# A change to a kernel

A Trainium2 kernel in Tile for eight cores. Each change is traced through the code before it is run; then its result is given, and at the end why.

## The inputs

From the reference program:

~~~python
kernel_name = 'mk_prb_d1_jaxref_r8_249ffe'
~~~

The reference program's inputs, by name, type and shape, before any split over the cores:

~~~text
L0_attn_u: bfloat16 [2, 2048, 128]
L0_attn_in_proj_w: bfloat16 [642, 128]
L0_attn_conv_w: bfloat16 [384, 1, 4]
L0_attn_conv_b: bfloat16 [384]
L0_attn_dt_bias: bfloat16 [2]
L0_attn_A_log: bfloat16 [2]
L0_attn_D_param: bfloat16 [2]
L0_attn_norm_w: bfloat16 [256]
L0_attn_out_proj_w: bfloat16 [128, 256]
L0_ffn_gate_w: bfloat16 [8, 128]
L0_ffn_w1: bfloat16 [8, 341, 128]
L0_ffn_w2: bfloat16 [8, 341, 128]
L0_ffn_w3: bfloat16 [8, 128, 341]
~~~

## The kernel

This version passes the check below.

~~~python
import contextlib
import numpy as np
import concourse.bass as bass
from concourse import mybir
BF = mybir.dt.bfloat16
F32 = mybir.dt.float32
ACT = mybir.ActivationFunctionType
ALU = mybir.AluOpType
ALL = ("core_a", "core_b", "hbm")
GROUPS = [list(range(8))]
M3 = (113, 113, 115)
BUFS = {"m": 2, "h1": 2, "h2": 2, "acc0": 1, "acc1": 1}
def input_shard_spec():
    return {
        "L0_ffn_w1": (ALL, None, None),
        "L0_ffn_w2": (ALL, None, None),
        "L0_ffn_w3": (ALL, None, None),
    }
def core_table():
    t = np.zeros((8, 128, 8), np.float32)
    for r in range(8):
        j = r % 4
        t[r, :, 0] = 1.0 if j > 0 else 0.0
        t[r, :, 1] = 1.0 if j > 0 else 0.0
        t[r, :, 2] = 1.0 if j > 1 else 0.0
        t[r, :, 3] = 1.0 if j > 2 else 0.0
        t[r, :, 4] = 1.0 - t[r, :, 2]
        t[r, :, 5] = 1.0 - t[r, :, 3]
    return t
def kernel(tc, ins, outs):
    nc = tc.nc
    pe, dve, act, pool, sp = nc.tensor, nc.vector, nc.scalar, nc.gpsimd, nc.sync
    u = ins["L0_attn_u"].rearrange("b l d -> (b l) d")
    ins = {k: (v[tuple(slice(None) for _ in v.shape)]) for k, v in ins.items()}
    win = ins["L0_attn_in_proj_w"]
    pid = nc.partition_id()
    table = nc.inline_tensor(core_table(), name="core_table")
    AP = bass.AP
    with (
        tc.sbuf_pool(name="sb", bufs=1) as sb,
        tc.sbuf_pool(name="rot", bufs=3) as rot,
        tc.psum_pool(name="ps", bufs=1) as ps,
        contextlib.ExitStack() as stack,
    ):
        walls = [sb.tile([128, 8, 2 * m + 128], BF, name=f"wall{j}") for j, m in enumerate(M3)]
        sall = sb.tile([128, 8, 130], BF, name="sall")
        bigs = [sb.tile([128, 8, 256], BF, name=f"big{h}") for h in range(2)]
        cc = stack.enter_context(tc.collective(replica_groups=GROUPS, shared_outs=[t[:] for t in (*walls, sall, *bigs)], sems=6))
        ET = mybir.EngineType
        stack.enter_context(tc.manual_schedule(engines={ET.Activation, ET.Pool, ET.PE, ET.DVE}))
        incs = []
        def send(k, dst, src):
            incs.append(cc.remote_dma_broadcast_einops(dst[:], src, remote_sem=cc.sems[k], repeat="R p f -> S p R f"))
        def arrived(k, dst):
            cc.wait_inc(cc.sems[k], incs[k], acquire=[dst[:]])
        def bank(name, tag="m"):
            return ps.tile([128, 512], F32, name=name, tag=tag, bufs=BUFS[tag])
        def bankb(name, tag="m"):
            return ps.tile([128, 1024], BF, name=name, tag=tag, bufs=BUFS[tag])
        def bcast_row(ap1d, n):
            return ap1d.unsqueeze(0).broadcast_to([128, n])
        alog = sb.tile([128, 2], BF, name="alog")
        act.dma_start(out=alog[:], in_=bcast_row(ins["L0_attn_A_log"], 2))
        wx = sb.tile([128, 3, 128], BF, name="wx")
        act.dma_start(out=wx[:], in_=win[256:640, :].rearrange("(p j) c -> p j c", j=3))
        cw = sb.tile([128, 3, 4], BF, name="cw")
        act.dma_start(out=cw[:], in_=ins["L0_attn_conv_w"].rearrange("(p j) o k -> p j (o k)", j=3))
        us = sb.tile([128, 5, 128], BF, name="us")
        pool.memset(us[:, 4, :], 0.0)
        onesb = sb.tile([128, 512], BF, name="onesb")
        dve.memset(onesb[:], 1.0)
        sp.dma_start(out=us[:, 0:4, :].rearrange("p (h j) c -> p h (j c)", h=2), in_=u[bass.ds(pid * 512, 512), :].rearrange("(h p j) c -> p h (j c)", h=2, j=2))
        sp.dma_start(out=us[0:3, 4, :], in_=u[bass.ds(((pid + 7) % 8) * 512 + 509, 3), :])
        tab = sb.tile([128, 8], F32, name="tab")
        sp.dma_start(out=tab[:], in_=table[bass.ds(pid, 1), :, :].rearrange("o p k -> p (o k)"))
        dg = sb.tile([10, 128], BF, name="dg")
        pool.dma_start(out=dg[0:2, :], in_=win[640:642, :])
        pool.dma_start(out=dg[2:10, :], in_=ins["L0_ffn_gate_w"][:, :])
        wz = sb.tile([128, 2, 128], BF, name="wz")
        sp.dma_start(out=wz[:], in_=win[0:256, :].rearrange("(p j) c -> p j c", j=2))
        w1n = sb.tile([115, 3, 128], BF, name="w1n")
        w2n = sb.tile([115, 3, 128], BF, name="w2n")
        w3n = sb.tile([128, 341], BF, name="w3n")
        for dst, src in ((w1n, ins["L0_ffn_w1"]), (w2n, ins["L0_ffn_w2"])):
            win3 = AP(tensor=src.tensor, offset=src.offset, ap=[[128, 115], [113 * 128, 3], [1, 128]])
            sp.dma_start(out=dst[:], in_=win3)
        sp.dma_start(out=w3n[:], in_=ins["L0_ffn_w3"][0, :, :])
        dtb = sb.tile([1, 2], BF, name="dtb")
        sp.dma_start(out=dtb[:], in_=ins["L0_attn_dt_bias"].unsqueeze(0))
        cbr = sb.tile([1, 384], BF, name="cbr")
        sp.dma_start(out=cbr[:], in_=ins["L0_attn_conv_b"].unsqueeze(0))
        dpar = sb.tile([128, 2], BF, name="dpar")
        sp.dma_start(out=dpar[:], in_=bcast_row(ins["L0_attn_D_param"], 2))
        cbc = sb.tile([128, 1], BF, name="cbc")
        for h in range(2):
            sp.dma_start(out=cbc[h * 64:(h + 1) * 64, :], in_=ins["L0_attn_conv_b"][320:384].unsqueeze(1))
        wo = sb.tile([128, 256], BF, name="wo")
        sp.dma_start(out=wo[:], in_=ins["L0_attn_out_proj_w"][:, :])
        nw = sb.tile([128, 2], BF, name="nw")
        sp.dma_start(out=nw[:], in_=ins["L0_attn_norm_w"].rearrange("(h p) -> p h", p=128))
        onesf = sb.tile([128, 128], F32, name="onesf")
        dve.memset(onesf[:], 1.0)
        epst = sb.tile([128, 1], F32, name="epst")
        dve.memset(epst[:], 1e-5)
        identb = sb.tile([128, 128], BF, name="identb")
        pool.affine_select(out=identb[:], in_=onesb[:, 0:128], pattern=[[1, 128]], compare_op=ALU.is_equal, fill=0.0, base=0, channel_multiplier=-1)
        wk = sb.tile([128, 3, 4, 128], BF, name="wk")
        def scale_taps(eng, j):
            eng.tensor_tensor(out=wk[:, j], in0=wx[:, j, :].unsqueeze(1).broadcast_to([128, 4, 128]), in1=cw[:, j, :].unsqueeze(2).broadcast_to([128, 4, 128]), op=ALU.mult)
        identf = sb.tile([128, 128], F32, name="identf")
        pool.affine_select(out=identf[:], in_=onesf[:], pattern=[[1, 128]], compare_op=ALU.is_equal, fill=0.0, base=0, channel_multiplier=-1)
        scale_taps(pool, 1)
        scale_taps(pool, 2)
        upf = sb.tile([128, 128], F32, name="upf")
        pool.affine_select(out=upf[:], in_=onesf[:], pattern=[[1, 128]], compare_op=ALU.is_ge, fill=0.0, base=0, channel_multiplier=-1)
        wss = [sb.tile([128, 2 * m + 128], BF, name=f"ws{j}") for j, m in enumerate(M3)]
        for j, m in enumerate(M3):
            pool.memset(wss[j][96:128, 2 * m:2 * m + 128], 0.0)
        warm = bank("warm")
        def warmup(n):
            for _ in range(n):
                pe.matmul(warm[:], lhsT=onesb[:, 0:128], rhs=onesb[:], start=True, stop=True)
        warmup(7)
        aneg = sb.tile([128, 2], F32, name="aneg")
        act.activation(out=aneg[:], in_=alog[:], func=ACT.Exp)
        st6 = sb.tile([128, 5, 6], F32, name="st6")
        mv = sb.tile([128, 5, 2], F32, name="mv")
        for i in range(5):
            dve.bn_stats(st6[:, i, :], us[:, i, :])
            dve.bn_aggr(mv[:, i, :], st6[:, i, :])
        rstd = sb.tile([128, 5], F32, name="rstd")
        act.activation(out=rstd[:], in_=mv[:, :, 1], func=ACT.Sqrt, bias=epst[:])
        dve.tensor_scalar(out=aneg[:], in0=aneg[:], scalar1=-1.0, scalar2=None, op0=ALU.mult)
        dve.reciprocal(out=rstd[:], in_=rstd[:])
        dve.tensor_tensor(out=rstd[:, 4:5], in0=rstd[:, 4:5], in1=tab[:, 0:1], op=ALU.mult)
        xn = sb.tile([128, 5, 128], BF, name="xn")
        for i in (4, 0, 1, 2, 3):
            dve.tensor_scalar(out=xn[:, i, :], in0=us[:, i, :], scalar1=mv[:, i, 0:1], scalar2=rstd[:, i:i + 1], op0=ALU.subtract, op1=ALU.mult)
        scale_taps(dve, 0)
        ptu = bankb("ptu")
        for i in range(4):
            pe.transpose(ptu[:, i * 128:(i + 1) * 128], us[:, i, :], identb[:])
        ptz = bankb("ptz", "acc0")
        wzT = sb.tile([128, 256], BF, name="wzT")
        dgT = sb.tile([128, 10], BF, name="dgT")
        for j in range(2):
            pe.transpose(ptz[:, j * 128:(j + 1) * 128], wz[:, j, :], identb[:])
        pe.transpose(ptz[:, 256:266], dg[:, :], identb[0:10, 0:10])
        act.copy(dgT[:], ptz[:, 256:266])
        uT = sb.tile([128, 512], BF, name="uT")
        act.copy(uT[:], ptu[:, 0:512])
        warmup(3)
        ptx = bankb("ptx", "h2")
        pe.transpose(ptx[:, 512:516], xn[0:4, 4, :], identb[0:4, 0:4])
        for i in range(4):
            pe.transpose(ptx[:, i * 128:(i + 1) * 128], xn[:, i, :], identb[:])
        xT = sb.tile([128, 516], BF, name="xT")
        def xpart(eng, h):
            o = xT[:, 4 + h * 256:260 + h * 256].rearrange("c (p j) -> c j p", j=2)
            i = ptx[:, h * 256:(h + 1) * 256].rearrange("c (j p) -> c j p", j=2)
            act.copy(o, i) if eng is act else eng.tensor_copy(o, i)
        dve.tensor_copy(xT[:, 1:4], ptx[:, 512:515])
        xpart(dve, 0)
        xpart(act, 1)
        wT = sb.tile([128, 4, 384], BF, name="wT")
        for hf in range(2):
            pt = bankb("ptw", "h1")
            for kk in range(2):
                for j in range(3):
                    o = kk * 384 + j * 128
                    pe.transpose(pt[:, o:o + 128], wk[:, j, hf * 2 + kk, :], identb[:])
            o = wT[:, hf * 2:hf * 2 + 2, :].rearrange("c k (p j) -> c k j p", j=3)
            i = pt[:, 0:768].rearrange("c (k j p) -> c k j p", k=2, j=3)
            if hf:
                act.copy(o, i)
            else:
                dve.tensor_copy(o, i)
        pdt = bank("pdt", "acc1")
        pdv = pdt[:, 0:8].rearrange("p (i h) -> p i h", h=2)
        pe.matmul(pdv, lhsT=onesb[0:1, 0:128], rhs=dtb[:].unsqueeze(1).broadcast_to([1, 4, 2]), start=True, stop=False, skip_group_check=True)
        for i in range(4):
            pe.matmul(pdv[:, i, :], lhsT=xT[:, 4 + i * 128:132 + i * 128], rhs=dgT[:, 0:2], start=False, stop=True, skip_group_check=True)
        dt = sb.tile([128, 2, 4], F32, name="dt")
        act.activation(out=dt[:], in_=pdv.rearrange("p i h -> p h i"), func=ACT.Softplus)
        dtA = sb.tile([128, 2, 4], F32, name="dtA")
        dve.tensor_tensor(out=dtA[:], in0=dt[:], in1=aneg[:].unsqueeze(2).broadcast_to([128, 2, 4]), op=ALU.mult)
        pxs = {}
        def conv_xb(i):
            px = pxs[i] = bank("px", "h1" if i < 2 else "h2")
            for k in range(4):
                pe.matmul(px[:, 0:320], lhsT=xT[:, i * 128 + k + 1:i * 128 + k + 129], rhs=wT[:, k, 0:320], start=(k == 0), stop=False)
            pe.matmul(px[:, 0:320], lhsT=onesb[0:1, 0:128], rhs=cbr[:, 0:320], start=False, stop=True)
        for j in range(3):
            m = M3[j]
            pt = ps.tile([128, 384], BF, name=f"ptf{j}", tag="m", bufs=2)
            pe.transpose(pt[:, 0:m], w1n[0:m, j, :], identb[0:m, 0:m])
            pe.transpose(pt[:, 128:128 + m], w2n[0:m, j, :], identb[0:m, 0:m])
            pe.transpose(pt[0:m, 256:384], w3n[:, j * 113:j * 113 + m], identb[:])
            if j == 0:
                conv_xb(0)
            src = pt[:, 0:256].rearrange("p (a b) -> p a b", a=2)[:, :, 0:m]
            dve.tensor_copy(wss[j][:, 0:2 * m].rearrange("p (a b) -> p a b", a=2), src)
            dve.tensor_copy(wss[j][0:m, 2 * m:2 * m + 128], pt[0:m, 256:384])
            send(j, walls[j], wss[j][:])
        pcum = bank("pcum", "acc1")
        pe.matmul(pcum[:, 0:8], lhsT=upf[:], rhs=dtA[:].rearrange("p h i -> p (h i)"), start=True, stop=True)
        cum = sb.tile([128, 2, 4], F32, name="cum")
        dve.tensor_copy(cum[:], pcum[:, 0:8].rearrange("p (h i) -> p h i", h=2))
        pg = bank("pg", "acc1")
        pgv = pg[:, 0:32].rearrange("p (i e) -> p i e", i=4)
        for i in range(4):
            pe.matmul(pgv[:, i, :], lhsT=uT[:, i * 128:(i + 1) * 128], rhs=dgT[:, 2:10], start=True, stop=True)
        pe.matmul(pg[:, 32:40], lhsT=onesb[:, 0:128], rhs=dgT[:, 2:10], start=True, stop=True)
        gs = sb.tile([128, 8], F32, name="gs")
        dve.tensor_copy(gs[:], pg[:, 32:40])
        lg = sb.tile([128, 4, 8], F32, name="lg")
        dve.tensor_tensor(out=lg[:], in0=gs[:].unsqueeze(1).broadcast_to([128, 4, 8]), in1=mv[:, 0:4, 0].unsqueeze(2).broadcast_to([128, 4, 8]), op=ALU.mult)
        dve.tensor_tensor(out=lg[:], in0=pgv, in1=lg[:], op=ALU.subtract)
        dve.tensor_tensor(out=lg[:], in0=lg[:], in1=rstd[:, 0:4].unsqueeze(2).broadcast_to([128, 4, 8]), op=ALU.mult)
        m8 = sb.tile([128, 4, 8], F32, name="m8")
        for i in range(4):
            dve.max(out=m8[:, i, :], in_=lg[:, i, :])
        ed = sb.tile([128, 4], F32, name="ed")
        dve.tensor_tensor(out=ed[:], in0=m8[:, :, 1], in1=m8[:, :, 0], op=ALU.subtract)
        act.activation(out=ed[:], in_=ed[:], func=ACT.Exp)
        L = sb.tile([128, 2, 4, 128], BF, name="L")
        Ld = sb.tile([128, 2, 4, 128], BF, name="Ld")
        Ec = sb.tile([128, 4, 128], F32, name="Ec")
        for h in range(2):
            pr = bank("pr")
            prv = pr[:].rearrange("p (i t) -> p i t", i=4)
            for i in range(4):
                pe.matmul(prv[:, i, :], lhsT=cum[:, h, i:i + 1].broadcast_to([128, 128]), rhs=identf[:], start=True, stop=True)
            ag = rot.tile([128, 4, 128], F32, name="ag", tag="ag", bufs=2)
            dve.tensor_tensor(out=ag[:], in0=prv, in1=cum[:, h, :].unsqueeze(2).broadcast_to([128, 4, 128]), op=ALU.subtract)
            act.activation(out=Ec[h * 64:(h + 1) * 64], in_=prv[h * 64:(h + 1) * 64], func=ACT.Exp)
            act.activation(out=L[:, h], in_=ag[:], func=ACT.Exp)
        iota = sb.tile([128, 8], F32, name="iota")
        pool.iota(iota[:], pattern=[[1, 8]], base=0, channel_multiplier=0, allow_small_or_imprecise_dtypes=True)
        c2w = sb.tile([128, 4, 2, 64], BF, name="c2w")
        for a in range(2):
            pool.tensor_copy(c2w[:, :, a, :], wT[:, :, 320:384])
        cbf = sb.tile([128, 1], F32, name="cbf")
        pool.tensor_copy(cbf[:], cbc[:])
        DI = sb.tile([128, 2, 128], BF, name="DI")
        for h in range(2):
            pool.tensor_tensor(out=DI[:, h, :], in0=identb[:], in1=dpar[:, h:h + 1].broadcast_to([128, 128]), op=ALU.mult)
        nw16 = sb.tile([128, 2], F32, name="nw16")
        pool.tensor_scalar(out=nw16[:], in0=nw[:], scalar1=16.0, scalar2=None, op0=ALU.mult)
        for h in range(2):
            pool.affine_select(out=L[:, h], in_=L[:, h], pattern=[[0, 4], [1, 128]], compare_op=ALU.is_ge, fill=0.0, base=0, channel_multiplier=-1)
            pool.tensor_tensor(out=Ld[:, h], in0=L[:, h], in1=dt[:, h, :].unsqueeze(2).broadcast_to([128, 4, 128]), op=ALU.mult)
        arrived(0, walls[0])
        ix = sb.tile([128, 4, 8], mybir.dt.uint32, name="ix")
        for i in range(4):
            dve.max_index(out=ix[:, i, :], in_max=m8[:, i, :], in_values=lg[:, i, :])
        ixf = sb.tile([128, 4, 2], F32, name="ixf")
        dve.tensor_copy(ixf[:], ix[:, :, 0:2])
        oh = sb.tile([128, 2, 4, 8], F32, name="oh")
        for k in range(2):
            dve.tensor_tensor(out=oh[:, k], in0=iota[:].unsqueeze(1).broadcast_to([128, 4, 8]), in1=ixf[:, :, k].unsqueeze(2).broadcast_to([128, 4, 8]), op=ALU.is_equal)
        tw = sb.tile([128, 2, 4], F32, name="tw")
        dve.tensor_scalar(out=tw[:, 1], in0=ed[:], scalar1=1.0, scalar2=None, op0=ALU.add)
        dve.reciprocal(out=tw[:, 0], in_=tw[:, 1])
        dve.tensor_tensor(out=tw[:, 1], in0=ed[:], in1=tw[:, 0], op=ALU.mult)
        for k in range(2):
            dve.tensor_tensor(out=oh[:, k], in0=oh[:, k], in1=tw[:, k].unsqueeze(2).broadcast_to([128, 4, 8]), op=ALU.mult)
        route = sb.tile([128, 4, 8], BF, name="route")
        dve.tensor_tensor(out=route[:], in0=oh[:, 0], in1=oh[:, 1], op=ALU.add)
        conv_xb(1)
        ptr = bankb("ptr")
        for i in range(4):
            pe.transpose(ptr[0:8, i * 128:(i + 1) * 128], route[:, i, :], identb[:])
        rT = sb.tile([8, 512], BF, name="rT")
        for h in range(2):
            dve.tensor_copy(rT[:, h * 256:(h + 1) * 256].rearrange("c (p j) -> c j p", j=2), ptr[0:8, h * 256:(h + 1) * 256].rearrange("c (j p) -> c j p", j=2))
        Rb = sb.tile([128, 8, 512], BF, name="Rb")
        for e in range(8):
            sp.dma_start(out=Rb[:, e, :], in_=rT[e:e + 1, :].unsqueeze(1).broadcast_to([1, 128, 512]))
        conv_xb(2)
        conv_xb(3)
        pc = bank("pc", "acc1")
        for k in range(4):
            pe.matmul(pc[:], lhsT=c2w[:, k].rearrange("p a b -> p (a b)"), rhs=xT[:, k + 1:k + 513], start=(k == 0), stop=(k == 3))
        act.copy(wzT[:].rearrange("c (p j) -> c j p", j=2), ptz[:, 0:256].rearrange("c (j p) -> c j p", j=2))
        xB = sb.tile([128, 4, 320], BF, name="xB")
        for i in range(4):
            act.activation(out=xB[:, i, :], in_=pxs[i][:, 0:320], func=ACT.Silu)
        C2 = sb.tile([128, 512], BF, name="C2")
        act.activation(out=C2[:], in_=pc[:], func=ACT.Silu, bias=cbf[:])
        sz = sb.tile([128, 2, 512], BF, name="sz")
        def gate_z(h):
            pz = bank("pz")
            pe.matmul(pz[:], lhsT=wzT[:, h * 128:(h + 1) * 128], rhs=xT[:, 4:516], start=True, stop=True)
            act.activation(out=sz[:, h, :], in_=pz[:], func=ACT.Silu)
        xrT = sb.tile([128, 8, 512], BF, name="xrT")
        units = [(hf, j, q) for hf in range(2) for j in range(3) for q in range(4)]
        accs = [None, None]
        live = {}
        def first(n):
            hf, j, q = units[n]
            m, wv = M3[j], walls[j]
            p1 = bank("p1", "h1")
            for e2 in range(2):
                pe.matmul(p1[0:m, e2 * 256:(e2 + 1) * 256], lhsT=wv[:, 2 * q + e2, 0:m], rhs=xT[:, 4 + hf * 256:260 + hf * 256], start=True, stop=True)
            s1 = rot.tile([128, 512], BF, name="s1", tag="s1", bufs=6)
            act.activation(out=s1[0:m, :], in_=p1[0:m, :], func=ACT.Silu)
            live[n] = s1
        def second(n):
            hf, j, q = units[n]
            m, wv = M3[j], walls[j]
            p2 = bank("p2", "h2")
            for e2 in range(2):
                pe.matmul(p2[0:m, e2 * 256:(e2 + 1) * 256], lhsT=wv[:, 2 * q + e2, m:2 * m], rhs=xrT[:, 2 * q + e2, hf * 256:(hf + 1) * 256], start=True, stop=True)
            a = rot.tile([128, 512], BF, name="a", tag="a", bufs=4)
            dve.tensor_tensor(out=a[0:m, :], in0=live[n][0:m, :], in1=p2[0:m, :], op=ALU.mult)
            live[n] = a
        def third(n):
            hf, j, q = units[n]
            m, wv = M3[j], walls[j]
            if accs[hf] is None:
                accs[hf] = ps.tile([128, 2, 128], F32, name="acc", tag=f"acc{hf}", bufs=1)
            av = live.pop(n)[:].rearrange("p (e t j) -> p e j t", e=2, j=2)
            for e2 in range(2):
                for jj in range(2):
                    pe.matmul(accs[hf][:, jj, :], lhsT=av[0:m, e2, jj, :], rhs=wv[0:m, 2 * q + e2, 2 * m:2 * m + 128],
                              start=(j == 0 and q == 0 and e2 == 0 and jj == 0), stop=(j == 2 and q == 3 and e2 == 1), skip_group_check=True)
        o = outs[0].rearrange("b l d -> (b l) d").rearrange("(r h p j) c -> h p r (j c)", r=8, h=2, j=2)
        def finish_half(hf):
            res = sb.tile([128, 2, 128], BF, name=f"res{hf}")
            dve.tensor_tensor(out=res[:], in0=t1[:, 2 * hf:2 * hf + 2], in1=accs[hf][:], op=ALU.add)
            send(4 + hf, bigs[hf], res[:].rearrange("p j c -> p (j c)"))
        def store_half(hf):
            arrived(4 + hf, bigs[hf])
            for q in range(2):
                sp.dma_start(out=o[hf][:, 4 * q:4 * q + 4, :], in_=bigs[hf][:, 4 * q:4 * q + 4, :])
        BT = sb.tile([64, 512], BF, name="BT")
        Bw = sb.tile([128, 4, 2, 64], BF, name="Bw")
        Mt = sb.tile([128, 2, 4, 128], BF, name="Mt")
        R = sb.tile([128, 3, 128], F32, name="R")
        pay = sb.tile([128, 130], BF, name="pay")
        pp = sb.tile([128, 3], F32, name="pp")
        CE = sb.tile([128, 512], BF, name="CE")
        sel = sb.tile([128, 3, 130], BF, name="sel")
        cf = sb.tile([128, 4], F32, name="cf")
        sin = sb.tile([128, 128], F32, name="sin")
        stot = sb.tile([128, 4, 128], BF, name="stot")
        yg = sb.tile([128, 2, 512], BF, name="yg")
        sq = sb.tile([128, 2, 512], BF, name="sq")
        woT = sb.tile([128, 2, 128], BF, name="woT")
        rr = sb.tile([128, 4], F32, name="rr")
        rsx = sb.tile([128, 4], F32, name="rsx")
        rsg = sb.tile([128, 4], mybir.dt.int32, name="rsg")
        rst = sb.tile([128, 4], F32, name="rst")
        t1 = sb.tile([128, 4, 128], F32, name="t1")
        held = {}
        def bt():
            ptb = bankb("ptb")
            for i in range(4):
                pe.transpose(ptb[0:64, i * 128:(i + 1) * 128], xB[:, i, 256:320], identb[:])
            dve.tensor_copy(BT[:], ptb[0:64, 0:512])
        def weighted_b():
            for h in range(2):
                pool.tensor_tensor(out=Bw[:, :, h, :], in0=xB[:, :, 256:320], in1=Ld[:, h, :, 127].unsqueeze(2).broadcast_to([128, 4, 64]), op=ALU.mult)
        def decays():
            dve.tensor_copy(pp[:, 0:1], Ec[:, 0, 127:128])
            for i in range(1, 3):
                dve.tensor_tensor(out=pp[:, i:i + 1], in0=pp[:, i - 1:i], in1=Ec[:, i, 127:128], op=ALU.mult)
            dve.tensor_tensor(out=pay[:, 128:130].bitcast(F32), in0=pp[:, 2:3], in1=Ec[:, 3, 127:128], op=ALU.mult)
        def states():
            psS = bank("psS")
            for i in range(4):
                for h in range(2):
                    pe.matmul(psS[h * 64:(h + 1) * 64, i * 128:(i + 1) * 128], lhsT=Bw[:, i, h, :], rhs=xB[:, i, h * 128:(h + 1) * 128], start=True, stop=True)
            dve.tensor_copy(R[:, 0, :], psS[:, 0:128])
            for i in range(1, 4):
                dst = R[:, i, :] if i < 3 else pay[:, 0:128]
                dve.scalar_tensor_tensor(out=dst, in0=R[:, i - 1, :], scalar=Ec[:, i, 127:128], in1=psS[:, i * 128:(i + 1) * 128], op0=ALU.mult, op1=ALU.add)
            send(3, sall, pay[:])
        def gram():
            pgm = held["pgm"] = bank("pgm")
            for i in range(4):
                pe.matmul(pgm[:, i * 128:(i + 1) * 128], lhsT=BT[:, i * 128:(i + 1) * 128], rhs=C2[0:64, i * 128:(i + 1) * 128], start=True, stop=True)
        def mix(h):
            dve.tensor_tensor(out=Mt[:, h], in0=Ld[:, h], in1=held["pgm"][:].rearrange("p (i t) -> p i t", i=4), op=ALU.mult)
            pool.tensor_tensor(out=Mt[:, h], in0=Mt[:, h], in1=DI[:, h, :].unsqueeze(1).broadcast_to([128, 4, 128]), op=ALU.add)
        def carry_in():
            arrived(3, sall)
            dve.tensor_copy(sel[:], sall[:, bass.ds((pid // 4) * 4, 3), :])
            selD = sel[:, :, 128:130].bitcast(F32)
            dve.tensor_scalar(out=cf[:, 3:4], in0=selD[:, 1, :], scalar1=tab[:, 2:3], scalar2=tab[:, 4:5], op0=ALU.mult, op1=ALU.add)
            dve.tensor_scalar(out=cf[:, 2:3], in0=selD[:, 2, :], scalar1=tab[:, 3:4], scalar2=tab[:, 5:6], op0=ALU.mult, op1=ALU.add)
            dve.tensor_scalar(out=cf[:, 1:2], in0=cf[:, 2:3], scalar1=tab[:, 2:3], scalar2=None, op0=ALU.mult)
            dve.tensor_scalar(out=cf[:, 0:1], in0=cf[:, 2:3], scalar1=cf[:, 3:4], scalar2=tab[:, 1:2], op0=ALU.mult, op1=ALU.mult)
        def carry_mix():
            dve.tensor_scalar(out=sin[:], in0=sel[:, 0, 0:128], scalar1=cf[:, 0:1], scalar2=None, op0=ALU.mult)
            dve.scalar_tensor_tensor(out=sin[:], in0=sel[:, 1, 0:128], scalar=cf[:, 1:2], in1=sin[:], op0=ALU.mult, op1=ALU.add)
            dve.scalar_tensor_tensor(out=sin[:], in0=sel[:, 2, 0:128], scalar=tab[:, 3:4], in1=sin[:], op0=ALU.mult, op1=ALU.add)
        def chunk_states():
            dve.tensor_copy(stot[:, 0, :], sin[:])
            for i in range(1, 4):
                dve.scalar_tensor_tensor(out=stot[:, i, :], in0=sin[:], scalar=pp[:, i - 1:i], in1=R[:, i - 1, :], op0=ALU.mult, op1=ALU.add)
        def outputs(h):
            py = bank("py")
            hs = slice(h * 64, (h + 1) * 64)
            for i in range(4):
                d = py[:, i * 128:(i + 1) * 128]
                pe.matmul(d, lhsT=xB[:, i, h * 128:(h + 1) * 128], rhs=Mt[:, h, i, :], start=True, stop=False)
                pe.matmul(d, lhsT=stot[hs, i, :], rhs=CE[hs, i * 128:(i + 1) * 128], start=False, stop=True)
            dve.tensor_tensor(out=yg[:, h, :], in0=py[:], in1=sz[:, h, :], op=ALU.mult)
            pool.tensor_tensor(out=sq[:, h, :], in0=yg[:, h, :], in1=yg[:, h, :], op=ALU.mult)
        def out_weights():
            pto = bankb("pto")
            for h in range(2):
                pe.transpose(pto[:, h * 128:(h + 1) * 128], wo[:, h * 128:(h + 1) * 128], identb[:])
            for h in range(2):
                dve.tensor_scalar(out=woT[:, h, :], in0=pto[:, h * 128:(h + 1) * 128], scalar1=nw16[:, h:h + 1], scalar2=None, op0=ALU.mult)
        def square_sums():
            pss = held["pss"] = bank("pss")
            sqv = sq[:].rearrange("p h (q t j) -> p h q j t", q=2, j=2)
            for i in range(4):
                for h in range(2):
                    pe.matmul(pss[:, i:i + 1], lhsT=sqv[:, h, i // 2, i % 2, :], rhs=onesb[:, 0:1], start=(h == 0), stop=(h == 1))
            dve.tensor_scalar(out=rsx[:], in0=pss[:, 0:4], scalar1=256e-5, scalar2=None, op0=ALU.add)
            dve.tensor_scalar(out=rsg[:], in0=rsx[:].bitcast(mybir.dt.int32), scalar1=1, scalar2=None, op0=ALU.logical_shift_right)
            dve.tensor_scalar(out=rr[:].bitcast(mybir.dt.int32), in0=rsg[:], scalar1=-1.0, scalar2=float(0x5F3759DF), op0=ALU.mult, op1=ALU.add)
        def newton(k):
            if k == 0:
                dve.tensor_tensor(out=rst[:], in0=rr[:], in1=rr[:], op=ALU.mult)
            elif k == 1:
                dve.scalar_tensor_tensor(out=rst[:], in0=rst[:], scalar=-0.5, in1=rsx[:], op0=ALU.mult, op1=ALU.mult)
            else:
                dve.scalar_tensor_tensor(out=rr[:], in0=rst[:], scalar=1.5, in1=rr[:], op0=ALU.add, op1=ALU.mult)
        def project():
            pm = held["pm"] = bank("pm")
            ygv = yg[:].rearrange("p h (q t j) -> p h q j t", q=2, j=2)
            for i in range(4):
                for h in range(2):
                    pe.matmul(pm[:, i * 128:(i + 1) * 128], lhsT=ygv[:, h, i // 2, i % 2, :], rhs=woT[:, h, :], start=(h == 0), stop=(h == 1))
        def residual(hf):
            for i in range(2 * hf, 2 * hf + 2):
                dve.scalar_tensor_tensor(out=t1[:, i, :], in0=held["pm"][:, i * 128:(i + 1) * 128], scalar=rr[:, i:i + 1], in1=us[:, i, :], op0=ALU.mult, op1=ALU.add)
        def scaled(*es):
            for e in es:
                dve.tensor_tensor(out=xrT[:, e, :], in0=xT[:, 4:516], in1=Rb[:, e, :], op=ALU.mult)
        weighted_b()
        gate_z(0)
        bt()
        gate_z(1)
        decays()
        states()
        gram()
        mix(0)
        first(0)
        scaled(0, 1)
        first(1)
        mix(1)
        pool.tensor_tensor(out=CE[:], in0=C2[:], in1=Ec[:].rearrange("p i t -> p (i t)"), op=ALU.mult)
        first(2)
        scaled(2, 3)
        second(0)
        first(3)
        scaled(4, 5)
        second(1)
        scaled(6, 7)
        arrived(1, walls[1])
        arrived(2, walls[2])
        plan = {
            2: [out_weights],
            3: [carry_in],
            4: [carry_mix],
            5: [chunk_states],
            6: [lambda: outputs(0)],
            7: [lambda: outputs(1)],
            9: [square_sums, project],
            15: [lambda: residual(0), lambda: finish_half(0)],
            16: [lambda: residual(1)],
            19: [lambda: store_half(0)],
        }
        for i in range(9):
            plan.setdefault(10 + i // 2, []).append(lambda i=i: newton(i % 3))
        AHEAD = 4
        for n in range(24):
            if n + AHEAD < 24:
                first(n + AHEAD)
            third(n)
            for f in plan.get(n, ()):
                f()
            if n + 2 < 24:
                second(n + 2)
        finish_half(1)
        store_half(1)
~~~

## The check

Each version is built for the chip and then run in the instruction-level simulator with its race detector on. The run must end, and the outputs must be finite and agree with the reference within bounds. A version can fail by a data race, a semaphore race, a deadlock, NaN or inf, wrong values, a read of memory that it has not written, or a refusal by the build. The simulator fills memory that was never written with NaN and refuses most reads of bytes that still belong to an earlier tile. Tile gives a tile its slot at its first write; tiles of one tag take their slots in the order in which the code first writes them, while other ready work may be reordered; a deadlock over slots is found when the kernel is built.

## Change 1, to the kernel above

~~~diff
--- before.py
+++ after.py
@@ -77,7 +77,6 @@
         pool.dma_start(out=dg[0:2, :], in_=win[640:642, :])
         pool.dma_start(out=dg[2:10, :], in_=ins["L0_ffn_gate_w"][:, :])
         wz = sb.tile([128, 2, 128], BF, name="wz")
-        sp.dma_start(out=wz[:], in_=win[0:256, :].rearrange("(p j) c -> p j c", j=2))
         w1n = sb.tile([115, 3, 128], BF, name="w1n")
         w2n = sb.tile([115, 3, 128], BF, name="w2n")
         w3n = sb.tile([128, 341], BF, name="w3n")
@@ -89,6 +88,7 @@
         sp.dma_start(out=dtb[:], in_=ins["L0_attn_dt_bias"].unsqueeze(0))
         cbr = sb.tile([1, 384], BF, name="cbr")
         sp.dma_start(out=cbr[:], in_=ins["L0_attn_conv_b"].unsqueeze(0))
+        sp.dma_start(out=wz[:], in_=win[0:256, :].rearrange("(p j) c -> p j c", j=2))
         dpar = sb.tile([128, 2], BF, name="dpar")
         sp.dma_start(out=dpar[:], in_=bcast_row(ins["L0_attn_D_param"], 2))
         cbc = sb.tile([128, 1], BF, name="cbc")
@@ -107,10 +107,10 @@
         wk = sb.tile([128, 3, 4, 128], BF, name="wk")
         def scale_taps(eng, j):
             eng.tensor_tensor(out=wk[:, j], in0=wx[:, j, :].unsqueeze(1).broadcast_to([128, 4, 128]), in1=cw[:, j, :].unsqueeze(2).broadcast_to([128, 4, 128]), op=ALU.mult)
+        for j in range(3):
+            scale_taps(pool, j)
         identf = sb.tile([128, 128], F32, name="identf")
         pool.affine_select(out=identf[:], in_=onesf[:], pattern=[[1, 128]], compare_op=ALU.is_equal, fill=0.0, base=0, channel_multiplier=-1)
-        scale_taps(pool, 1)
-        scale_taps(pool, 2)
         upf = sb.tile([128, 128], F32, name="upf")
         pool.affine_select(out=upf[:], in_=onesf[:], pattern=[[1, 128]], compare_op=ALU.is_ge, fill=0.0, base=0, channel_multiplier=-1)
         wss = [sb.tile([128, 2 * m + 128], BF, name=f"ws{j}") for j, m in enumerate(M3)]
@@ -127,41 +127,41 @@
         mv = sb.tile([128, 5, 2], F32, name="mv")
         for i in range(5):
             dve.bn_stats(st6[:, i, :], us[:, i, :])
+        for i in range(5):
             dve.bn_aggr(mv[:, i, :], st6[:, i, :])
         rstd = sb.tile([128, 5], F32, name="rstd")
         act.activation(out=rstd[:], in_=mv[:, :, 1], func=ACT.Sqrt, bias=epst[:])
         dve.tensor_scalar(out=aneg[:], in0=aneg[:], scalar1=-1.0, scalar2=None, op0=ALU.mult)
+        unused = sb.tile([128, 1], F32, name="unused")
+        act.activation(out=unused[:], in_=epst[:], func=ACT.Softplus)
         dve.reciprocal(out=rstd[:], in_=rstd[:])
         dve.tensor_tensor(out=rstd[:, 4:5], in0=rstd[:, 4:5], in1=tab[:, 0:1], op=ALU.mult)
         xn = sb.tile([128, 5, 128], BF, name="xn")
         for i in (4, 0, 1, 2, 3):
             dve.tensor_scalar(out=xn[:, i, :], in0=us[:, i, :], scalar1=mv[:, i, 0:1], scalar2=rstd[:, i:i + 1], op0=ALU.subtract, op1=ALU.mult)
-        scale_taps(dve, 0)
         ptu = bankb("ptu")
         for i in range(4):
             pe.transpose(ptu[:, i * 128:(i + 1) * 128], us[:, i, :], identb[:])
-        ptz = bankb("ptz", "acc0")
-        wzT = sb.tile([128, 256], BF, name="wzT")
+        ptd = bankb("ptd", "acc1")
+        pe.transpose(ptd[:, 0:10], dg[:, :], identb[0:10, 0:10])
         dgT = sb.tile([128, 10], BF, name="dgT")
-        for j in range(2):
-            pe.transpose(ptz[:, j * 128:(j + 1) * 128], wz[:, j, :], identb[:])
-        pe.transpose(ptz[:, 256:266], dg[:, :], identb[0:10, 0:10])
-        act.copy(dgT[:], ptz[:, 256:266])
-        uT = sb.tile([128, 512], BF, name="uT")
-        act.copy(uT[:], ptu[:, 0:512])
+        act.copy(dgT[:], ptd[:, 0:10])
         warmup(3)
-        ptx = bankb("ptx", "h2")
-        pe.transpose(ptx[:, 512:516], xn[0:4, 4, :], identb[0:4, 0:4])
-        for i in range(4):
-            pe.transpose(ptx[:, i * 128:(i + 1) * 128], xn[:, i, :], identb[:])
-        xT = sb.tile([128, 516], BF, name="xT")
-        def xpart(eng, h):
-            o = xT[:, 4 + h * 256:260 + h * 256].rearrange("c (p j) -> c j p", j=2)
-            i = ptx[:, h * 256:(h + 1) * 256].rearrange("c (j p) -> c j p", j=2)
-            act.copy(o, i) if eng is act else eng.tensor_copy(o, i)
-        dve.tensor_copy(xT[:, 1:4], ptx[:, 512:515])
-        xpart(dve, 0)
-        xpart(act, 1)
+        ptfs = []
+        def expert_T(j):
+            m = M3[j]
+            pt = ps.tile([128, 384], BF, name=f"ptf{j}", tag="h2" if j else "m", bufs=2)
+            pe.transpose(pt[:, 0:m], w1n[0:m, j, :], identb[0:m, 0:m])
+            pe.transpose(pt[:, 128:128 + m], w2n[0:m, j, :], identb[0:m, 0:m])
+            pe.transpose(pt[0:m, 256:384], w3n[:, j * 113:j * 113 + m], identb[:])
+            src = pt[:, 0:256].rearrange("p (a b) -> p a b", a=2)[:, :, 0:m]
+            act.copy(wss[j][:, 0:2 * m].rearrange("p (a b) -> p a b", a=2), src)
+            act.copy(wss[j][0:m, 2 * m:2 * m + 128], pt[0:m, 256:384])
+            send(j, walls[j], wss[j][:])
+        expert_T(0)
+        warmup(1)
+        expert_T(1)
+        warmup(1)
         wT = sb.tile([128, 4, 384], BF, name="wT")
         for hf in range(2):
             pt = bankb("ptw", "h1")
@@ -171,10 +171,15 @@
                     pe.transpose(pt[:, o:o + 128], wk[:, j, hf * 2 + kk, :], identb[:])
             o = wT[:, hf * 2:hf * 2 + 2, :].rearrange("c k (p j) -> c k j p", j=3)
             i = pt[:, 0:768].rearrange("c (k j p) -> c k j p", k=2, j=3)
-            if hf:
-                act.copy(o, i)
-            else:
-                dve.tensor_copy(o, i)
+            dve.tensor_copy(o, i)
+        ptx = bankb("ptx", "acc0")
+        pe.transpose(ptx[:, 512:516], xn[0:4, 4, :], identb[0:4, 0:4])
+        for i in range(4):
+            pe.transpose(ptx[:, i * 128:(i + 1) * 128], xn[:, i, :], identb[:])
+        xT = sb.tile([128, 516], BF, name="xT")
+        act.copy(xT[:, 1:4], ptx[:, 512:515])
+        for h in range(2):
+            act.copy(xT[:, 4 + h * 256:260 + h * 256].rearrange("c (p j) -> c j p", j=2), ptx[:, h * 256:(h + 1) * 256].rearrange("c (j p) -> c j p", j=2))
         pdt = bank("pdt", "acc1")
         pdv = pdt[:, 0:8].rearrange("p (i h) -> p i h", h=2)
         pe.matmul(pdv, lhsT=onesb[0:1, 0:128], rhs=dtb[:].unsqueeze(1).broadcast_to([1, 4, 2]), start=True, stop=False, skip_group_check=True)
@@ -190,18 +195,10 @@
             for k in range(4):
                 pe.matmul(px[:, 0:320], lhsT=xT[:, i * 128 + k + 1:i * 128 + k + 129], rhs=wT[:, k, 0:320], start=(k == 0), stop=False)
             pe.matmul(px[:, 0:320], lhsT=onesb[0:1, 0:128], rhs=cbr[:, 0:320], start=False, stop=True)
-        for j in range(3):
-            m = M3[j]
-            pt = ps.tile([128, 384], BF, name=f"ptf{j}", tag="m", bufs=2)
-            pe.transpose(pt[:, 0:m], w1n[0:m, j, :], identb[0:m, 0:m])
-            pe.transpose(pt[:, 128:128 + m], w2n[0:m, j, :], identb[0:m, 0:m])
-            pe.transpose(pt[0:m, 256:384], w3n[:, j * 113:j * 113 + m], identb[:])
-            if j == 0:
-                conv_xb(0)
-            src = pt[:, 0:256].rearrange("p (a b) -> p a b", a=2)[:, :, 0:m]
-            dve.tensor_copy(wss[j][:, 0:2 * m].rearrange("p (a b) -> p a b", a=2), src)
-            dve.tensor_copy(wss[j][0:m, 2 * m:2 * m + 128], pt[0:m, 256:384])
-            send(j, walls[j], wss[j][:])
+        expert_T(2)
+        uT = sb.tile([128, 512], BF, name="uT")
+        act.copy(uT[:], ptu[:, 0:512])
+        conv_xb(0)
         pcum = bank("pcum", "acc1")
         pe.matmul(pcum[:, 0:8], lhsT=upf[:], rhs=dtA[:].rearrange("p h i -> p (h i)"), start=True, stop=True)
         cum = sb.tile([128, 2, 4], F32, name="cum")
@@ -235,6 +232,9 @@
             dve.tensor_tensor(out=ag[:], in0=prv, in1=cum[:, h, :].unsqueeze(2).broadcast_to([128, 4, 128]), op=ALU.subtract)
             act.activation(out=Ec[h * 64:(h + 1) * 64], in_=prv[h * 64:(h + 1) * 64], func=ACT.Exp)
             act.activation(out=L[:, h], in_=ag[:], func=ACT.Exp)
+        conv_xb(1)
+        conv_xb(2)
+        conv_xb(3)
         iota = sb.tile([128, 8], F32, name="iota")
         pool.iota(iota[:], pattern=[[1, 8]], base=0, channel_multiplier=0, allow_small_or_imprecise_dtypes=True)
         c2w = sb.tile([128, 4, 2, 64], BF, name="c2w")
@@ -267,7 +267,6 @@
             dve.tensor_tensor(out=oh[:, k], in0=oh[:, k], in1=tw[:, k].unsqueeze(2).broadcast_to([128, 4, 8]), op=ALU.mult)
         route = sb.tile([128, 4, 8], BF, name="route")
         dve.tensor_tensor(out=route[:], in0=oh[:, 0], in1=oh[:, 1], op=ALU.add)
-        conv_xb(1)
         ptr = bankb("ptr")
         for i in range(4):
             pe.transpose(ptr[0:8, i * 128:(i + 1) * 128], route[:, i, :], identb[:])
@@ -277,8 +276,10 @@
         Rb = sb.tile([128, 8, 512], BF, name="Rb")
         for e in range(8):
             sp.dma_start(out=Rb[:, e, :], in_=rT[e:e + 1, :].unsqueeze(1).broadcast_to([1, 128, 512]))
-        conv_xb(2)
-        conv_xb(3)
+        ptz = bankb("ptz", "acc0")
+        for j in range(2):
+            pe.transpose(ptz[:, j * 128:(j + 1) * 128], wz[:, j, :], identb[:])
+        wzT = sb.tile([128, 256], BF, name="wzT")
         pc = bank("pc", "acc1")
         for k in range(4):
             pe.matmul(pc[:], lhsT=c2w[:, k].rearrange("p a b -> p (a b)"), rhs=xT[:, k + 1:k + 513], start=(k == 0), stop=(k == 3))
@@ -404,9 +405,9 @@
             py = bank("py")
             hs = slice(h * 64, (h + 1) * 64)
             for i in range(4):
-                d = py[:, i * 128:(i + 1) * 128]
-                pe.matmul(d, lhsT=xB[:, i, h * 128:(h + 1) * 128], rhs=Mt[:, h, i, :], start=True, stop=False)
-                pe.matmul(d, lhsT=stot[hs, i, :], rhs=CE[hs, i * 128:(i + 1) * 128], start=False, stop=True)
+                pe.matmul(py[:, i * 128:(i + 1) * 128], lhsT=xB[:, i, h * 128:(h + 1) * 128], rhs=Mt[:, h, i, :], start=(i == 0), stop=False, skip_group_check=True)
+            for i in range(4):
+                pe.matmul(py[:, i * 128:(i + 1) * 128], lhsT=stot[hs, i, :], rhs=CE[hs, i * 128:(i + 1) * 128], start=False, stop=True, skip_group_check=True)
             dve.tensor_tensor(out=yg[:, h, :], in0=py[:], in1=sz[:, h, :], op=ALU.mult)
             pool.tensor_tensor(out=sq[:, h, :], in0=yg[:, h, :], in1=yg[:, h, :], op=ALU.mult)
         def out_weights():
~~~

### Trace

1. The diff, hunk by hunk.
   - The `wz` load moves later in the `sp` list; bytes unchanged.
   - `scale_taps` runs on `pool` for j = 0, 1, 2, before `identf`; `wk` is touched.
   - `bn_stats` and `bn_aggr` are split into two loops; `st6`, `mv`.
   - A Softplus into a new `unused` tile `[128, 1]` F32 is added on ACT; `scale_taps(dve, 0)` goes.
   - The `dg` transpose moves to `ptd`, tag `acc1`; `ptz` moves down to the `wzT` use, still `acc0`; the `uT` copy moves down.
   - `expert_T(j)` replaces the `ptf` loop: `ptf0` in tag `m`, `ptf1` and `ptf2` in `h2`; copies on ACT. `warmup(1)` is called after `expert_T(0)` and after `expert_T(1)`.
   - Both `wT` copies go to DVE; `ptx` moves to `acc0`, with its copies on ACT.
   - `expert_T(2)`, the `uT` copy and `conv_xb(0)` follow `dtA`; `conv_xb(1..3)` move up behind the `L` loop.
   - `outputs` gets two loops over i with `start=(i == 0)`.

2. The `wz` load. The first reader is `pe.transpose(ptz[...], wz[:, j, :], identb[:])`, now far below the load. The load is still traced before it, so Tile records the read after write. Closed.

3. `scale_taps` on `pool`. Inputs `wx` and `cw` come from `act.dma_start` lines above; the output `wk[:, j]` is SBUF, so no GpSimd access to PSUM arises. All three j are written before the `wk` transposes. Closed.

4. `bn_stats` and `bn_aggr`. Trip 0 writes `st6[:, 0, :]` and trip 4 `st6[:, 4, :]`; the second loop reads the same slices. `rstd` reads `mv[:, :, 1]` after all five. `unused` is 4 bytes per partition, its input `epst` was set by `dve.memset`, and nobody reads it. Closed.

5. Tag `m` has two slots (`"m": 2`). Its tiles by first write are `warm`, `ptu`, `ptf0`, `pr`, and so on. `warm` is written by `warmup(7)` and takes slot 0. `ptu` is written by the four `us` transposes and takes slot 1. Question: which slot is free when `pe.transpose(pt[:, 0:m], w1n[0:m, j, :], ...)` of `expert_T(0)` first writes `ptf0`?

6. Slot 0. The accessors of `warm` are `warmup(7)`, `warmup(3)` and, new here, two calls of `warmup(1)`. A tile's release depends on all its accessors. The last accessor is the `warmup(1)` behind `expert_T(1)`, and both new calls stand after the `ptf0` transposes on PE. In the old code the last one was `warmup(3)`, ahead of `ptf0`, so slot 0 was free then.

7. Slot 1. The only reader of `ptu` is `act.copy(uT[:], ptu[:, 0:512])`. It used to stand before `warmup(3)`. It now stands after `expert_T(2)`, and on ACT it comes behind `act.copy(wss[j][:, 0:2 * m]..., src)` for j = 0, which reads `ptf0`.

8. Can the engine order be changed so that a slot comes free? The kernel enters `tc.manual_schedule(engines={ET.Activation, ET.Pool, ET.PE, ET.DVE})`, which names both PE and ACT. Read as its name says, these engines keep the written order. Then PE stops at the first `ptf0` transpose and never reaches `warmup(1)`, so slot 0 is held. ACT stops at the `ptf0` copy and never reaches the `uT` copy, so slot 1 is held. Both routes to a slot lead back to `ptf0`: a closed cycle. If PE or ACT could be reordered, `warmup(1)` (operand `onesb` only) or the `uT` copy would be ready earlier and the cycle would open. The printed code shows the manual form, with the reordering given up for those engines.

9. The other tags. `acc1`: `ptd` is read by the `dgT` copy before `pdt`; then `pcum`, `pg` and `pc` follow, each read before the next is written, and the accumulator comes last. `acc0`: `ptx` is drained by the `xT` copies before `ptz`, and `ptz` is drained by the `wzT` copy before `accs[0]`. `h1`: both `ptw` tiles are drained by DVE before `px` of i = 0 and 1. `h2`: `ptf1` and `ptf2` are drained by ACT before `conv_xb(2)` and `conv_xb(3)`. No cycle in these.

10. `expert_T`. The copies cover `wss[0][:, 0:226]` from `pt` columns 0:113 and 128:241 over all 128 partitions, while the transposes fill 128 output rows from `w1n[0:113]`, so the source is fully written. `wss[0][0:113, 226:354]` overlaps the `pool.memset` of partitions 96 to 127, which is traced earlier. The sends keep order 0, 1, 2 and semaphores 0, 1, 2. Closed.

11. `conv_xb(0)` needs `xT` and `wT`, both copied above it. Columns 1:4 of `xT` come from `act.copy(xT[:, 1:4], ptx[:, 512:515])`, and columns 4:516 from the two halves. `uT` is copied before `pg` reads it. Closed.

12. `outputs`. Does one `start` for four column ranges lose a sum? On i = 0 `start=True` clears the written bits of the whole bank. For i = 1 to 3 the bits of columns 128 to 511 are clear, so the matmul overwrites and sets them. The Trainium skill's PSUM page states this form for disjoint columns. The second loop adds on set bits. The moved `start` gives the same sums.

13. Weighing. The numbers, PSUM bits and DMA readers check out. The one fault is tag `m`: at `ptf0` both slots belong to `warm` and `ptu`, whose last accessors stand behind `ptf0` on PE and ACT. With the written order kept on those engines, it is met on every run while the kernel is built, before any value is computed. The forecast is a deadlock over slots; the residual doubt is how far the manual schedule pins the order.

Verdict before the run: it deadlocks (chance of passing: 12 in 100).

### Result

The version deadlocked.

~~~text
concourse.bass_interp.DeadlockException: Deadlock detected!
Tile ptf0_226 (needed by I-227, InstMatmult from kernel.py::154) is waiting for a slot of tag 'm' of pool 'ps' (bufs=2); all of that tag's slots are held by ptu_214, warm_179.
If the tiles on a line above must be live at the same time, raise bufs= for their tag or give some of them another tag.
Core 0, ins I-228, InstMatmult from kernel.py::155 deadlocked waiting for instruction I-227, InstMatmult from kernel.py::154 to start in instruction I-228
Core 0, ins I-229, InstMatmult from kernel.py::156 deadlocked waiting for instruction I-227, InstMatmult from kernel.py::154 to start in instruction I-229
Core 0, ins I-229, InstMatmult from kernel.py::156 deadlocked waiting for instruction I-228, InstMatmult from kernel.py::155 to start in instruction I-229
Core 0, ins I-230, InstTensorCopy from kernel.py::158 deadlocked waiting for instruction I-228, InstMatmult from kernel.py::155 to complete in instruction I-230
Core 0, ins I-230, InstTensorCopy from kernel.py::158 deadlocked waiting for instruction I-227, InstMatmult from kernel.py::154 to complete in instruction I-230
Core 0, ins I-230, InstTensorCopy from kernel.py::158 deadlocked waiting for instruction I-229, InstMatmult from kernel.py::156 to complete in instruction I-230
Core 0, ins I-231, InstTensorCopy from kernel.py::159 deadlocked waiting for instruction I-228, InstMatmult from kernel.py::155 to complete in instruction I-231
Core 0, ins I-231, InstTensorCopy from kernel.py::159 deadlocked waiting for instruction I-227, InstMatmult from kernel.py::154 to complete in instruction I-231
Core 0, ins I-231, InstTensorCopy from kernel.py::159 deadlocked waiting for instruction I-229, InstMatmult from kernel.py::156 to complete in instruction I-231
Core 0, ins I-231, InstTensorCopy from kernel.py::159 deadlocked waiting for instruction I-230, InstTensorCopy from /op
~~~

## Trying a fix

Steps 5 to 8 of the trace found it: ptf0_226 is what `expert_T(0)` first writes at I-227, warm_179 is held by the two `warmup(1)` calls and ptu_214 by the late `uT` copy. `ptf0` needs a slot of another tag; `h1` has both free.

~~~diff
--- before.py
+++ after.py
@@ -151,5 +151,5 @@
         def expert_T(j):
             m = M3[j]
-            pt = ps.tile([128, 384], BF, name=f"ptf{j}", tag="h2" if j else "m", bufs=2)
+            pt = ps.tile([128, 384], BF, name=f"ptf{j}", tag="h2" if j else "h1", bufs=2)
             pe.transpose(pt[:, 0:m], w1n[0:m, j, :], identb[0:m, 0:m])
             pe.transpose(pt[:, 128:128 + m], w2n[0:m, j, :], identb[0:m, 0:m])
~~~

`ptf0` takes one free `h1` slot and the first `ptw` the other. The second `ptw` waits for a release by the `wss[0]` copies on ACT or the `wT` copy on DVE; neither needs a later PE instruction. `warm` and `ptu` are both finished before `pr` asks for `m`. The bank total stays eight. The remaining risk is an ordering or value fault in the moved lines that the build never reached; the recount found none. Chance of passing: 88 in 100.

The patched version passed the check.

The run confirms that `ptf0` in `h1` lets the build finish and the check pass; the patched version was not run on a chip. The patch cures the fault for the check and keeps every move of the change. It gives up some freedom in `h1`: the second `ptw` must now wait for `ptf0` or the first `ptw` to be released. Putting the `uT` copy back ahead of `expert_T(0)` would free a slot of `m` too, but would take back that move.

## Why change 1 failed

A tile keeps its slot until its last accessor, by Tile's slot rule; the message shows who waits and who holds the slots, not why they are held. With PE and ACT in written order and all of the tag's slots held, a new tile can take a slot only if the last use of some earlier holder can run without waiting for the new tile's first write, through the order on one engine or through data. `warmup(1)` waited for it on PE itself; the `uT` copy waited behind the `ptf0` copies on ACT, which need that write. In the kernel before the change, `warmup(3)` and the `uT` copy both stood ahead of `ptf0`, so both slots of `m` came free in time.

On a chip. The build stops while the instructions are being ordered, so no program exists and nothing reaches a chip.

The trace in hindsight. The forecast was right, and steps 5 to 8 decided it. Step 8 took the fixed order of PE and ACT from the name `manual_schedule`; the deadlock shows that this order was not opened up, which settles the doubt left in step 13. Step 9's clearance of the other tags fits the pass of the patched version, which keeps those uses and adds `ptf0` to `h1`.

To carry over. When a change moves a tile's first write or its last use, or adds a late use, list the tiles of that tag by first write and check that each new tile's slot is freed by instructions that do not wait, directly or through the written order of their engine, for the new tile's first write. A last use written later on another engine is harmless if nothing it waits for leads back to that write.
